# A change to a kernel

A Trainium2 kernel in raw Bass for eight cores. Each change is traced through the code before it is run; then its result is given, and at the end why.

## The inputs

From the reference program:

~~~python
kernel_name = 'mk_conv_attn_hybrid_d2_conv_nchw96_83e6d9'
~~~

The reference program's inputs, by name, type and shape, before any split over the cores:

~~~text
x: float32 [8, 96, 56, 56]
L0_conv_w_qkv: float32 [288, 96]
L0_conv_b_qkv: float32 [288]
L0_conv_w_dm: float32 [49, 64, 7, 7]
L0_conv_b_dm: float32 [49]
L0_conv_bias_table: float32 [49, 3]
L0_conv_w_proj: float32 [96, 96]
L0_conv_b_proj: float32 [96]
L1_attn_Wqkv: float32 [96, 288]
L1_attn_bqkv: float32 [288]
L1_attn_Wff: float32 [96, 96]
L1_attn_bff: float32 [96]
L1_ffn_W1: float32 [384, 96]
L1_ffn_b1: float32 [384]
L1_ffn_W2: float32 [96, 384]
L1_ffn_b2: float32 [96]
~~~

## The kernel

This version passes the check below. Parts that the changes do not touch are left out, as marked.

~~~python
import concourse.bass as bass
from concourse import mybir
from contextlib import ExitStack
F32, F32R, BF16 = mybir.dt.float32, mybir.dt.float32r, mybir.dt.bfloat16
F16, F8 = mybir.dt.float16, mybir.dt.float8e5
ALU = mybir.AluOpType
ACT = mybir.ActivationFunctionType
AX = mybir.AxisListType
CORES = 8
C, H, W = 96, 56, 56
N = H * W
NH, HD, WIN = 3, 32, 7
NO = WIN * WIN
PAD = WIN // 2
HP, WP = H + 2 * PAD, W + 2 * PAD
CA = C + 1
ROWS2 = H // 2
ROWP = HP // 2
NP = 7
TILES = 15
# ... lines 21 to 24 left out
ZERO, HALF, TWO, MTWO, ONE, MONE, INF = range(NP)
# ... lines 26 to 32 left out
KH = 2 * HD
# ... lines 34 to 38 left out
T = 4
# ... lines 40 to 42 left out
T = 4
QW = T + WIN - 1
NQ = QW * QW
NB1 = W // T
NB = NB1 * NB1
HB = NB // 2
UNITS = NH * 4
SEG, LEAD = 131, 30
NCH = 7
CP = N // NCH
CB = NB // NCH
SR = CP // W + 2 * PAD
VR = 6
# ... lines 56 to 58 left out
STRIPS = 5
PT = CP // 4
LH, LD = 6, 16
FF = 3
CHAIN = 4
NW = 16
AV = (("value_sum", 0, 0), ("windows", 0, 2), ("windows", 0, 3), ("project", 1), ("tok_split", 2),
      ("value_sum", 0, 1), ("tok_n", 2), ("residual", 1), ("windows", -1, 0), ("value_sum", 0, 2), ("tok_t", 1),
      ("value_sum", 0, 3), ("windows", -1, 1), ("gram", 2))
# ... lines 68 to 86 stand in the diff
        for k in range(NP):
            out.append(("conv", h, k, 0))
            if h or k:
                out.append(("evac", h - (k == 0), (k - 1) % NP))
            out += early.get((h, k), [])
            if h and 1 <= k < 5:
                out.append(("soft_max", 4 * h - 5 + k))
            out += mid.get((h, k), [])
            if GROUPS[k] == 2:
                out.append(("conv", h, k, 1))
            if h == 0 and k + 2 < NP:
                out.append(("w", k + 2))
            ahead = NP * h + k + 2
            if ahead < NP * NH:
                out.append(("qk", *divmod(ahead, NP)))
            if h and 1 <= k < 5:
                out.append(("soft_exp", 4 * h - 5 + k))
            if h and 2 <= k < 6:
                out.append(("probs", 4 * h - 6 + k))
            out += late.get((h, k), [])
            if h == 1 and k == 0:
                out.append(("quantise",))
            elif h and prep < 11:
                out.append(("prep", prep))
# ... lines 111 to 121 stand in the diff
            if 0 <= t < NCH:
                if what == "windows":
                    out += [("windows", t * 7 + q) for q in range(*ZSUB[m[0]]) if t * 7 + q >= 6]
                elif what == "value_sum":
                    out += [("value_sum", t * ZG + m[0])] + ONCE.get(t * ZG + m[0], [])
                else:
                    out.append((what, t, *m))
    out.append(("gram_sum",))
    out += [("chain", c) for c in range(CHAIN)]
    for k in range(NCH + 3):
        for what, behind, *m in SLOT:
            if what == "attn":
                out += [("attn", t) for t in (range(2) if k == 0 else (k + 1,)) if t < NCH]
# ... lines 135 to 138 left out
def build(nc, x_d, w_qkv, b_qkv, w_dm, b_dm, table, w_proj, b_proj, wqkv1, bqkv1, wff, bff,
          w1, b1, w2, b2, out_d):
    ctx = ExitStack()
    with ctx:
        def sb(name, shape, dt=F32):
            return ctx.enter_context(nc.sbuf_tensor(name, shape, dt))
        x_img = x_d.rearrange("b c h w -> (b c) (h w)")
        out_img = out_d.rearrange("b c h w -> (b c) (h w)")
        PS = [ctx.enter_context(nc.psum_tensor(f"bank{b}", [128, 512], F32)) for b in range(8)]
# ... lines 148 to 151 left out
        prep_ps = PS[7]
        win_ps, z_ps = (PS[2], PS[0], PS[1]), PS[6:8]
        proj_ps, tok1_ps, gram_ps = PS[5], PS[3], PS[4]
        tok_t_ps = PS[5]
        token_ps, attn_ps = (PS[3], PS[0]), (PS[6], PS[7])
        hid_ps, y_ps = (PS[5], PS[4], PS[1]), PS[2]
        ident = sb("ident", [128, 128])
        identb = sb("identb", [128, 128], BF16)
        x1 = sb("x1", [C, N])
# ... lines 161 to 174 left out
        wpt = sb("wpt", [C, C])
        ph = sb("ph", [CA, NH, C])
# ... lines 177 to 180 left out
        wqt = sb("wqt", [C, CA])
# ... lines 182 to 185 left out
        w1t = sb("w1t", [C, FF * 128], BF16)
        w2t = sb("w2t", [128, FF, C], BF16)
        b1q = sb("b1q", [128, FF]); b2q = sb("b2q", [C, 1])
        with ExitStack() as conv_ctx:
# ... lines 190 to 192 left out
            pl = conv_ctx.enter_context(nc.sbuf_tensor("pl", [128, NP, PN], F32))
            qkh, qkl = (conv_ctx.enter_context(nc.sbuf_tensor(n, [128, NP, PN], F32R)) for n in ("qkh", "qkl"))
            wch, wcl = (conv_ctx.enter_context(nc.sbuf_tensor(n, [128, 2 * NP - 1, YT * 2 * NO], F32R))
# ... lines 196 to 198 left out
        strips = [sb(f"strip{t}", [CA, NB1 * SR * QW]) for t in range(STRIPS)]
        assert 2 * VR * 4 * 128 * 2 + 2 * NB1 * SR * QW * 4 <= (6 + 4 + 2 + NP) * PN * 4
        z_sb = sb("z_sb", [CA, 2, CB * NH * T * T])
        zx = sb("zx", [128, N])
        xo = sb("xo", [C, 2, CP])
# ... lines 204 to 217 stand in the diff
        s_w1 = ws[:, 384:672].rearrange("p (m c) -> p m c", m=FF)
        s_w2 = ws[0:C, 672:1056]
        s_b1 = ws[:, 1056:1059]
        s_b2 = ws[0:C, 1059:1060]
        s_w1q = ws[:, 1064:1136].bitcast(F8).rearrange("p (m c) -> p m c", m=FF)
        s_w2q = ws[0:C, 1136:1232].bitcast(F8)
        s_b1q = ws[:, 1232:1233].bitcast(F8)[:, 0:FF]
        s_b2q = ws[0:C, 1233:1234].bitcast(F8)[:, 0:1]
        s_w1b = ws[:, 1240:1384].bitcast(BF16).rearrange("p (m c) -> p m c", m=FF)
        s_w2b = ws[0:C, 1384:1576].bitcast(BF16)
        dm_n = KH * WIN
        s_ah = ah[:, :, :].rearrange("p b n -> p (b n)").bitcast(F32)
        s_raw = s_ah[0:NO, 0:dm_n * WIN]
        s_ring = s_ah[0:NO, 0:WSLOTS * KH * (WIN + 2)].rearrange("p (k n) -> p k n", k=WSLOTS)
        s_tap = al[:, :, :].rearrange("p b n -> p (b n)").bitcast(F32)[0:NO, 0:WIN * KH * (WIN + 2)]
# ... lines 233 to 239 stand in the diff
         lt_ok mx_ok sub_ok ex_ok sm_ok rs_ok exw_ok pt_ok ah_ok al_ok
# ... lines 241 to 250 stand in the diff
         lt_ok, mx_ok, sub_ok, ex_ok, sm_ok, rs_ok, exw_ok, pt_ok, ah_ok, al_ok,
# ... lines 252 to 263 stand in the diff
            return NP * h + k
        def raw_bank(n):
            return raw_ps[n] if n < len(raw_ps) else raw_ps[0]
        def conv_bank(gg):
            return conv_ps[gg % 3][0:2 * NO, 0:MN]
        def conv_released(e, gg):
            h, k = divmod(gg, NP)
            if k in KACT:
                e.wait_ge(ev_act, len(KACT) * h + KACT.index(k) + 1)
            else:
                e.wait_ge(ev_free, len(KDVE) * h + KDVE.index(k) + 1)
        def weight(k, grp):
# ... lines 276 to 281 stand in the diff
            if k in (ZERO, INF):
                return s_tap[:, 3 if k == INF else 4 * grp, :]
            return s_ring[:, (2 * (k - HALF) + grp) % WSLOTS, :]
        def combined(k, grp):
            n = (2 * (k - HALF) + grp) % WSLOTS
            return s_ring[:, n:n + 1, KH:KH * (WIN + 1)]
        def wt_bank(k, grp):
            return wt_ps[weight(k, grp) % 2][:, 0:YT * 2 * NO]
        def diagonal(slot, vy):
            flat = exw[:, slot * 2 + vy, 0:T * (SEG + 1)]
            return flat.rearrange("p (x s) -> p x s", s=SEG + 1)[:, :, LEAD:LEAD + WIN * QW]\
                .rearrange("p x (i j) -> p x i j", j=QW)[:, :, :, 0:WIN]
        def unit(g):
            return g // 2 % 2, g // 4, g % 2
        def lt_bank(g):
            return PS[6] if g % 2 and g < UNITS - 2 else PS[3]
# ... lines 298 to 305 left out
            return lt_bank(g) if vy else pt_ps
        def probs_ps(g, vy):
            return probs_bank(g, vy)[0:NQ, 0:T * HB].rearrange("p (b x) -> p b x", x=T)
        def win_v(q):
# ... lines 310 to 315 stand in the diff
                    stages[what](*a)
        block = ctx.enter_context(nc.Block())
        @block.sync
        def _(e):
            for k in range(2):
                e.dma_start(x1[:, k * N // 2:(k + 1) * N // 2], x_img[:, k * N // 2:(k + 1) * N // 2])\
                 .then_inc(x_in[k], 16)
            for dst, src in (
                    (s_qkv, w_qkv.rearrange("(m o) c -> o m c", m=3)),
                    (wqk[C:CA, :, 0:HD], b_qkv[0:C].rearrange("(a h o) -> a h o", a=1, h=NH)),
                    (wqk[C:CA, :, HD:2 * HD], b_qkv[C:2 * C].rearrange("(a h o) -> a h o", a=1, h=NH))):
                e.dma_start(dst, src, allow_slow_non_contiguous=True).then_inc(w_qk_in, 16)
            e.dma_start(s_raw, w_dm.rearrange("o c y x -> o (c y x)")).then_inc(w_dm_in, 16)
            for dst, src in (
# ... lines 330 to 339 left out
                e.dma_start(dst, src, allow_slow_non_contiguous=True).then_inc(w_in, 16)
            def ffn_out(t):
                e.wait_ge(o_ok, t + 1)
                e.dma_start(out_img[:, t * CP:(t + 1) * CP], xo[:, t % 2, :]).then_inc(out_ok[t % 2], 16)
            run({"ffn_out": ffn_out})
            for k in range(2):
                e.wait_ge(out_ok[k], 16 * ((NCH + 1 - k) // 2))
        @block.gpsimd
        def _(e):
            made = [0]
            def const(ins):
                ins.then_inc(const_ok, 1)
                made[0] += 1
                e.wait_ge(const_ok, made[0])
# ... lines 354 to 370 left out
            const(e.memset(bass.AP(pl, INF * PN + TILES - 1, [[NP * PN, 128], [TILES, ROWP]]), 0.0))
            assert made[0] == N_CONST_QK
            const(e.memset(exw[:, :, :], 0.0))
            const(e.tensor_copy(identb[:, :], ident[:, :]))
            const(e.memset(mask[:, :], float(LD) ** -0.5))
            blocks(mask, LD)
            const(e.memset(bfr[0:C, :], 0.0))
            assert made[0] == N_CONST
            e.wait_ge(gn_var2, 1)
# ... lines 380 to 386 stand in the diff
                    e.wait_ge(qk_lo, NP * NH)
# ... lines 388 to 395 stand in the diff
                dst = strip_buf[t % STRIPS].rearrange("p (b y x) -> p b y x", y=SR, x=QW)
                e.tensor_copy(dst, src).then_inc(strip_ok, 1)
                if t == 2:
                    const(e.memset(tok[:, :, :, C:CA], 1.0))
                    const(e.memset(thl[:, 0, :, :, CA:128], 0.0))
                    const(e.memset(thl[:, 1, :, :, CA:128], 0.0))
                    assert made[0] == N_ALL
            def rstd(n):
                e.wait_ge(mv_ok, n + 1)
                e.tensor_scalar(trs[:, n % 2, :], tmv[:, n % 2, :, 1], 1e-5, None, ALU.add).then_inc(eps_ok, 1)
                e.wait_ge(eps_ok, n + 1)
                e.tensor_tensor(trs[:, n % 2, :], trs[:, n % 2, :], mhalf[0:PT, :], ALU.pow).then_inc(trs_ok, 1)
            def tok_split(t):
                e.wait_ge(th_ok, t + 1)
                e.tensor_tensor(thl[:, t % 2, :, 1, 0:CA], tok[:, t % 2, :, :],
                                thl[:, t % 2, :, 0, 0:CA], ALU.subtract).then_inc(tl_ok, 1)
            def ffn_out(t):
                e.wait_ge(y16b_ok, t + 1)
                if t >= 2:
                    e.wait_ge(out_ok[t % 2], 16 * (t // 2))
                e.tensor_tensor(xo[:, t % 2, :], x1[:, t * CP:(t + 1) * CP], y16, ALU.add).then_inc(o_ok, 1)
            run({"strip": strip_part, "tok_t": rstd, "tok_split": tok_split,
# ... lines 418 to 423 stand in the diff
            e.wait_ge(gn_var, 1)
            e.matmul(gn_ps[0:C, 0:1], gmat[:, :], gdv[:, 2:3], start=True, stop=True).then_inc(gn_mm, 1)
            e.wait_ge(const_ok, N_CONST_QK)
# ... lines 427 to 435 stand in the diff
                    e.wait_ge(ring_ok, 1)
                for grp in range(GROUPS[k]):
                    n = weight(k, grp)
                    if n >= 2:
                        e.wait_ge(wcl_ok, n - 1)
                    for yy in range(2 * YT):
# ... lines 442 to 455 stand in the diff
                g = 4 * h + n
                if h == 0:
                    e.wait_ge(wqk_ok, 3)
                    e.wait_ge(gn_var2, 1)
# ... lines 460 to 463 left out
                for f in range(2):
                    last = e.matmul(raw_bank(g)[64 * f:64 * f + 64, 0:(r1 - r0) * WP], wqk[:, h, :],
                                    xp_v[:, 2 * r0 + f:2 * r1:2, :], start=True, stop=True)
                last.then_inc(raw_mm, 1)
            def conv(h, k, part):
                gg = product(h, k)
                if part == 0:
                    if h == 0:
                        e.wait_ge(wcl_ok, weight(k, GROUPS[k] - 1) + 1)
# ... lines 473 to 475 left out
                for y in range(YT):
                    for term, (wt, src) in enumerate(((wch, qkh), (wch, qkl), (wcl, qkh))):
                        rhs = bass.AP(src, k * PN + y * TILES + part, [[NP * PN, 128], [TILES, 2], [2 * TILES, NB1], [1, NB1]])
                        last = e.matmul(conv_bank(gg), wt[:, weight(k, part), y * 2 * NO:(y + 1) * 2 * NO], rhs,
                                        start=(part == 0 and y == 0 and term == 0),
                                        stop=(part == GROUPS[k] - 1 and y == YT - 1 and term == 2))
                if part == GROUPS[k] - 1:
                    last.then_inc(conv_ok, 1)
            def prep(n):
                b = prep_ps
                if n == 0:
                    e.wait_ge(w_in, 16 * NW)
                    e.wait_ge(const_ok, N_CONST)
                else:
                    e.wait_ge(prep_ok, n)
                if n == 0:
                    ins = e.transpose(b[0:C, 0:C], s_proj, ident[0:C, 0:C])
                elif n == 1:
                    ins = e.transpose(b[0:C, 0:CA], wa[:, 0:C], ident[0:CA, 0:CA])
                elif n < 2 + FF:
                    e.wait_ge(quant_ok2, 1)
                    ins = e.transpose(b[0:C, 0:64].bitcast(BF16), s_w1b[:, n - 2, :], identb[:, :])
                elif n < 2 + 2 * FF:
                    m = n - 2 - FF
                    ins = e.transpose(b[:, 0:C // 2].bitcast(BF16), s_w2b[:, m * 128:(m + 1) * 128],
                                      identb[0:C, 0:C])
                else:
                    h = n - 2 - 2 * FF
                    ins = e.matmul(b[0:CA, 0:C], wv[h * HD:(h + 1) * HD, :], wpt[h * HD:(h + 1) * HD, :],
                                   start=True, stop=True)
                ins.then_inc(prep_pe, 1)
            def soft_max(g):
                e.wait_ge(lg_ok, LAST_LG * (g // 4 + 1))
                e.wait_ge(ev_free, len(KDVE) * (g // 4 + 1))
                if g == UNITS - 1:
                    e.wait_ge(al_ok, 2 * g)
                elif g >= 2:
                    e.wait_ge(al_ok, 2 * g - 2)
                for x in range(T):
                    last = e.transpose(lt_bank(g)[0:HB, x * 2 * NO:(x + 1) * 2 * NO], lg_v(g, x),
                                       ident[0:2 * NO, 0:2 * NO])
                last.then_inc(lt_ok, 1)
            def probs(g):
                e.wait_ge(exw_ok, g + 1)
                if g:
                    e.wait_ge(al_ok, 2 * g - 1)
                for vy in range(2):
                    o0 = LEAD - QW * (2 * (g % 2) + vy)
                    for px in range(T):
                        o = px * SEG + o0
                        last = e.transpose(probs_bank(g, vy)[0:NQ, px:T * (HB - 1) + px + 1:T],
                                           exw[:, g % 2 * 2 + vy, o:o + NQ], ident[0:HB, 0:HB])
                    last.then_inc(pt_ok, 1)
            def windows(q):
# ... lines 530 to 532 left out
                if q == 0:
                    e.wait_ge(raw_ok, 4 * NH)
# ... lines 535 to 540 left out
                for b in range(4):
                    by, bx = (4 * q + b) // NB1 - 2 * t, (4 * q + b) % NB1
                    o = (bx * SR + T * by) * QW
                    last = e.transpose(win_ps[q % 3][0:NQ, b * CA:(b + 1) * CA],
                                       strip_buf[t % STRIPS][:, o:o + NQ], ident[0:CA, 0:CA])
                last.then_inc(win_ok, 1)
            def value_sum(zg):
# ... lines 548 to 550 left out
                e.wait_ge(al_ok, 2 * UNITS if 4 * q1 > HB else 2 * UNITS - 4)
                if zg >= 2:
                    e.wait_ge(z_ok, zg - 1)
                else:
                    e.wait_ge(prep_ok, 11)
                for q in range(q0, q1):
                    for b in range(4):
                        blk = 4 * q + b
                        o = (blk - 4 * q0) * NH * T * T
                        for n, (a, v) in enumerate(((ah, vh), (al, vh), (ah, vl))):
                            last = e.matmul(z_ps[zg % 2][:, o:o + NH * T * T], v[:, q % VR, b, :],
                                            a[0:NQ, blk, :], start=(n == 0), stop=(n == 2))
                last.then_inc(z_mm, 1)
            def project(t):
# ... lines 565 to 568 left out
                for h in range(NH):
                    last = e.matmul(proj_ps[0:C, 0:CP], ph[:, h, :], zv[:, :, h * T * T:(h + 1) * T * T],
                                    start=(h == 0), stop=(h == NH - 1))
                last.then_inc(proj_ok, 1)
            def to_tokens(bank, t):
                for k in range(4):
                    last = e.transpose(bank[0:PT, k * C:(k + 1) * C],
                                       x1[:, t * CP + k * PT:t * CP + (k + 1) * PT], ident[0:C, 0:C])
                return last
            def tok_transpose(t):
                e.wait_ge(x1_ok, t + 1)
                e.wait_ge(tok_ok, t)
                e.wait_ge(al_ok, 2 * UNITS)
                to_tokens(tok1_ps, t).then_inc(tok_t, 1)
            def gram(t):
                e.wait_ge(x1_ok, min(t + 2, NCH))
# ... lines 585 to 589 left out
                for k in range(4):
                    for n, (a, b) in enumerate(((0, 0), (0, 1), (1, 0))):
                        last = e.matmul(gram_ps[:, 0:CA], thl[:, t % 2, k, a, :], thl[:, t % 2, k, b, 0:CA],
                                        start=(t == 0 and k == 0 and n == 0),
                                        stop=(t == NCH - 1 and k == 3 and n == 2))
                last.then_inc(gram_ok, 1)
            def chain(c):
                if c == 0:
                    e.wait_ge(gs_ok, 1)
                    e.wait_ge(xt_t, NCH)
                else:
                    e.wait_ge(chain_ok, c)
                lhs, rhs, m = ((gs, wa[:, 2 * C:3 * C], CA), (t_m, wa[:, C:2 * C], C),
                               (kv, wf[:, :], C), (wqt[:, :], r_m, CA))[c]
                e.matmul(hid_ps[0][0:m, 0:C], lhs, rhs, start=True, stop=True).then_inc(chain_mm, 1)
            def attn(t):
                e.wait_ge(chain_ok, CHAIN)
                e.wait_ge(t1_ok, max(t - 1, 0))
                e.matmul(attn_ps[t % 2][0:C, 0:CP], m_m[:, :], zx[0:CA, t * CP:(t + 1) * CP],
                         start=True, stop=True).then_inc(attn_mm, 1)
            def ln2(t):
                e.wait_ge(t1_ok, t + 1)
# ... lines 612 to 621 stand in the diff
                    e.wait_ge(xq_ok, t + 1)
                    for m in range(FF):
                        if t:
                            e.wait_ge(h16_ok, FF * (t - 1) + m + 1)
                        e.matmul(hid_ps[m][:, 0:CP], w1t[:, m * 128:(m + 1) * 128], xq[t % 2], start=True, stop=True)\
                         .then_inc(hid_mm, 1)
            def ffn_out(t):
                e.wait_ge(h8_ok, FF * (t + 1))
                e.wait_ge(y16_ok, t)
                for m in range(FF):
# ... lines 632 to 638 stand in the diff
        @block.scalar
        def _(e):
            def copy(out, in_):
                return e.activation(out, in_, ACT.Copy)
# ... lines 643 to 654 stand in the diff
                    scaled(wch[:, weight(k, grp), :], wt_bank(k, grp), GSCALE[k]).then_inc(wch_ok, 1)
            def raw(h, n):
                g = 4 * h + n
                e.wait_ge(raw_mm, g + 1)
                if h and n == 0:
                    e.wait_ge(xf_ok, XF_OPS * (h - 1) + XF_READY[ONE] - 1)
                r0, r1 = RAW[n]
                src = bass.AP(raw_bank(g), 0, [[512, 128], [1, 6], [WP, r1 - r0], [T, TILES]])
                copy(dx[:, :, r0 * TILES:r1 * TILES].rearrange("p s (r n) -> p s r n", n=TILES), src)\
                    .then_inc(raw_ok, 1)
            def qk(h, k):
                gg = product(h, k)
                e.wait_ge(xf_ok, XF_OPS * h + XF_READY[k])
                if h:
                    e.wait_ge(conv_ok, gg - NP + 1)
                copy(qkh[:, k, :], pl[:, k, :]).then_inc(qk_hi, 1)
            def evac(h, k):
                if k in KACT:
                    e.wait_ge(conv_ok, product(h, k) + 1)
                    e.wait_ge(ev_ok, LAST_EV * h)
                    if k == ONE:
                        e.wait_ge(ev_free, len(KDVE) * h + 1)
                    slot = {ZERO: 0, HALF: 1, TWO: 2, ONE: 2}[k]
                    copy(ev[:, slot, :], conv_bank(product(h, k))).then_inc(ev_act, 1)
            def quantise():
# ... lines 680 to 685 stand in the diff
            def probs(g):
                if g == 0:
                    e.wait_ge(wcl_ok, 2 * NP - 1)
                for vy in range(2):
                    e.wait_ge(pt_ok, 2 * g + vy + 1)
                    copy(probs_v(ah, g, vy), probs_ps(g, vy)).then_inc(ah_ok, 1)
            def windows(q):
                e.wait_ge(win_ok, q + 1)
                if q == 0:
                    e.wait_ge(const_ok, N_WIN)
                if q >= VR:
                    e.wait_ge(z_mm, group_of_quad(q - VR) + 1)
                copy(vh[:, q % VR, :, 0:CA], win_v(q)).then_inc(vh_ok, 1)
            def value_sum(zg):
# ... lines 700 to 703 left out
                n0, n1 = (4 * NH * T * T * b for b in ZSUB[sub])
                copy(z_sb[:, t % 2, n0:n1], z_ps[zg % 2][0:CA, 0:n1 - n0]).then_inc(z_ok, 1)
            def tok_split(t):
                e.wait_ge(tok_ok, t + 1)
                if t >= 2:
                    e.wait_ge(gram_ok, t - 1)
                else:
                    e.wait_ge(const_ok, N_ALL)
                copy(thl[:, t % 2, :, 0, 0:CA], tok[:, t % 2, :, :]).then_inc(th_ok, 1)
# ... lines 713 to 727 stand in the diff
                e.wait_ge(h8_ok, max(f - 1, 0))
                h = h16[:, f % 2, :]
                copy(h, hid_ps[m][:, 0:CP]).then_inc(h16_ok, 1)
                if m < FF - 1:
                    e.wait_ge(h16_ok, f + 1)
                    e.activation(h, h, ACT.Relu, bias=b1q[:, m:m + 1]).then_inc(h16b_ok, 1)
            def ffn_out(t):
# ... lines 735 to 742 stand in the diff
            e.memset(s_tap.rearrange("p k (y c) -> p k y c", c=KH)[:, :, 0:WIN + 2:WIN + 1, :], 0.0).then_inc(dm_pad_ok, 1)
            for k in range(NCH):
                if k in (0, NCH // 2):
                    e.wait_ge(x_in[k // 3], 16)
                last = e.bn_stats(gst[:, k, :], x1[:, k * CP:(k + 1) * CP])
            last.then_inc(gst_ok, 1)
# ... lines 749 to 753 left out
            e.tensor_tensor(gdv[:, 1:2], gmv[:, 0:1], gdv[:, 0:1], ALU.subtract).then_inc(gn_mean, 1)
# ... lines 755 to 760 left out
            e.wait_ge(w_qk_in, 16 * 3)
            e.tensor_scalar(wqk[C:CA, :, 0:HD], wqk[C:CA, :, 0:HD], scale, None, ALU.mult).then_inc(wqk_ok, 1)
            e.wait_ge(wqk_pe, 1)
            e.tensor_scalar(wqk[0:C, :, 0:HD], PS[6][0:C, 0:C].rearrange("p (h o) -> p h o", h=NH), scale,
                            None, ALU.mult).then_inc(wqk_ok, 1)
            e.wait_ge(wqk_pe, 2)
            e.tensor_copy(wqk[0:C, :, HD:2 * HD], PS[7][0:C, 0:C].rearrange("p (h o) -> p h o", h=NH))\
             .then_inc(wqk_ok, 1)
            e.wait_ge(gn_rs, 1)
# ... lines 770 to 775 stand in the diff
                    e.wait_ge(comb_ok, mixes[0])
                mixes[0] += 1
                e.scalar_tensor_tensor(out, a, by, b, ALU.mult, ALU.add).then_inc(comb_ok, 1)
            def combine(k):
# ... lines 780 to 786 stand in the diff
                    e.wait_ge(ring_ok, 1)
                elif 2 * (k - HALF) >= WSLOTS:
                    e.wait_ge(wt_pe, weight(k - WSLOTS // 2, 1) + 1)
                mixed(combined(k, 0), mix(1, 2), by, mix(0, 1))
                mixed(combined(k, 1), tap(5, 6), by, mix(2, 3))
                assert mixes[0] == COMB_READY[k]
            def weights_low(k):
                for grp in range(GROUPS[k]):
                    n = weight(k, grp)
                    e.wait_ge(wch_ok, n + 1)
                    e.scalar_tensor_tensor(wcl[:, n, :], wt_bank(k, grp), GSCALE[k], wch[:, n, :].bitcast(F32),
                                           ALU.mult, ALU.subtract).then_inc(wcl_ok, 1)
            steps = [0]
            def stepped(out, a, by, b):
# ... lines 801 to 803 left out
                e.scalar_tensor_tensor(out, a, by, b, ALU.mult, ALU.add).then_inc(xf_ok, 1)
            def flat(t, a, b):
                return t[:, a:b, :].rearrange("p s n -> p (s n)")
            def transform(h, step):
                if h:
                    e.wait_ge(qk_lo, NP * (h - 1) + XF_FREE[step])
# ... lines 810 to 831 left out
            def bias():
                e.wait_ge(w_in, 16 * NW)
                e.tensor_scalar(bo[:, :], bo[:, :], bdm[:, 0:1], None, ALU.add).then_inc(bias_ok, 1)
            def quantise():
                e.wait_ge(w_in, 16 * NW)
                e.tensor_copy(s_w1q, s_w1, saturate=False)
                e.tensor_copy(s_w2q, s_w2, saturate=False)
                e.tensor_copy(s_b1q, s_b1, saturate=False)
                e.tensor_copy(s_b2q, s_b2, saturate=False).then_inc(quant_ok, 1)
                e.wait_ge(quant_ok, 1)
                e.tensor_copy(s_w1b, s_w1q)
# ... lines 843 to 862 stand in the diff
            def evac(h, k):
                if k not in KDVE:
                    return
                m = conv_bank(product(h, k))
# ... lines 867 to 870 left out
                e.wait_ge(conv_ok, product(h, k) + 1)
                if k == MTWO:
                    e.wait_ge(ev_act, len(KACT) * h + 3)
                    e.tensor_tensor(c, e2, m, ALU.add).then_inc(ev_ok, 1)
                    e.tensor_tensor(d, e2, m, ALU.subtract).then_inc(ev_free, 1)
# ... lines 876 to 878 left out
                    e.scalar_tensor_tensor(v1, d, 4.0, eh, ALU.mult, ALU.add).then_inc(ev_ok, 1)
                    e.wait_ge(ev_ok, n0 + 2)
                    e.tensor_tensor(v0, v0, e0, ALU.add).then_inc(ev_ok, 1)
                    e.scalar_tensor_tensor(c, c, 16.0, eh, ALU.mult, ALU.add).then_inc(ev_ok, 1)
                    e.wait_ge(ev_ok, n0 + 3)
                    e.scalar_tensor_tensor(d, d, 64.0, eh, ALU.mult, ALU.add).then_inc(ev_ok, 1)
                elif k == MONE:
# ... lines 886 to 889 left out
                    e.scalar_tensor_tensor(e1, e1, bh, m, ALU.add, ALU.subtract).then_inc(ev_free, 1)
                    e.wait_ge(lt_ok, 4 * h)
                    e.wait_ge(comb_ok, COMB_READY[MONE])
# ... lines 893 to 895 left out
                    e.scalar_tensor_tensor(lg[:, 1, :], v1, 0.5, e1, ALU.mult, ALU.add).then_inc(lg_ok, 1)
                    e.scalar_tensor_tensor(lg[:, 2, :], c, 0.25, a, ALU.mult, ALU.add).then_inc(lg_ok, 1)
                    e.scalar_tensor_tensor(d, d, 0.125, e1, ALU.mult, ALU.add).then_inc(ev_ok, 1)
# ... lines 899 to 901 left out
            def soft_max(g):
# ... lines 903 to 909 left out
            def soft_exp(g):
# ... lines 911 to 915 left out
                if g == 0:
                    e.wait_ge(const_ok, N_CONST)
                e.wait_ge(pt_ok, max(2 * g - 2, 0))
                for vy in range(2):
                    last = e.tensor_tensor(
# ... lines 921 to 923 left out
                last.then_inc(exw_ok, 1)
            def probs(g):
                for vy in range(2):
                    e.wait_ge(ah_ok, 2 * g + vy + 1)
                    e.tensor_tensor(probs_v(al, g, vy), probs_ps(g, vy), probs_v(ah, g, vy), ALU.subtract)\
                     .then_inc(al_ok, 1)
            def windows(q):
# ... lines 931 to 933 left out
            def residual(t):
                e.wait_ge(proj_ok, t + 1)
                e.wait_ge(xb_ok, 1)
                for br in range(2):
# ... lines 938 to 940 left out
                    last = e.tensor_tensor(rows, pv, rows, ALU.add)
                last.then_inc(x1_ok, 1)
            def token_stats(n, bank):
                for k in range(4):
                    last = e.bn_stats(tst[:, n % 2, k, :], bank[0:PT, k * C:(k + 1) * C])
                last.then_inc(st_ok, 1)
                e.wait_ge(st_ok, n + 1)
                for k in range(4):
                    last = e.bn_aggr(tmv[:, n % 2, k, :], tst[:, n % 2, k, :])
                last.then_inc(mv_ok, 1)
            def normalise(n, bank, out, done, **kw):
                e.wait_ge(trs_ok, n + 1)
                for k in range(4):
                    last = e.tensor_scalar(out[:, k, 0:C], bank[0:PT, k * C:(k + 1) * C], tmv[:, n % 2, k, 0:1],
                                           trs[:, n % 2, k:k + 1], ALU.subtract, ALU.mult, **kw)
                last.then_inc(done, 1)
# ... lines 957 to 964 left out
            def gram_sum():
                e.wait_ge(gram_ok, NCH)
                e.tensor_copy(gs, gram_ps[0:CA, 0:CA]).then_inc(gs_ok, 1)
            def chain(c):
                e.wait_ge(chain_mm, c + 1)
                b = hid_ps[0]
                if c == 0:
                    ins = e.tensor_copy(t_m, b[0:CA, 0:C])
                elif c == 1:
                    ins = e.tensor_tensor(kv, b[0:C, 0:C], mask[:, :], ALU.mult)
                elif c == 2:
                    ins = e.tensor_copy(r_m, b[0:C, 0:C])
                else:
                    ins = e.tensor_tensor(m_m[:, :], b[0:CA, 0:C], bfr[:, :], ALU.add)
                ins.then_inc(chain_ok, 1)
            def attn(t):
                e.wait_ge(attn_mm, t + 1)
                v = x1[:, t * CP:(t + 1) * CP]
                e.tensor_tensor(v, attn_ps[t % 2][0:C, 0:CP], v, ALU.add).then_inc(t1_ok, 1)
            def ln2(t):
# ... lines 985 to 992 stand in the diff
                if m == 0 and t >= 2:
                    e.wait_ge(y_mm, t - 1)
                if m == FF - 1:
                    e.wait_ge(h16_ok, f + 1)
                if m < FF - 1:
                    e.wait_ge(h16b_ok, (FF - 1) * t + m + 1)
                else:
                    e.tensor_scalar(h, h, b1q[:, m:m + 1], 0.0, ALU.add, ALU.max).then_inc(h16c_ok, 1)
                    e.wait_ge(h16c_ok, t + 1)
                e.tensor_copy(h8[:, t % 2, m, :], h, saturate=False).then_inc(h8_ok, 1)
# ... lines 1003 to 1009 stand in the diff
_INS = ["x", "L0_conv_w_qkv", "L0_conv_b_qkv", "L0_conv_w_dm", "L0_conv_b_dm", "L0_conv_bias_table",
        "L0_conv_w_proj", "L0_conv_b_proj", "L1_attn_Wqkv", "L1_attn_bqkv", "L1_attn_Wff", "L1_attn_bff",
        "L1_ffn_W1", "L1_ffn_b1", "L1_ffn_W2", "L1_ffn_b2"]
def kernel(**inputs):
# ... lines 1014 to 1018 left out
    for name in _INS:
        a = np.ascontiguousarray(inputs[name])
        for core in range(CORES):
            maps[core][f"in_{name}"] = a[core:core + 1] if name == "x" else a
        shape = maps[0][f"in_{name}"].shape
        args.append(nc.dram_tensor(f"in_{name}", shape, mybir.dt.from_np(a.dtype), kind="ExternalInput").ap())
    args.append(nc.dram_tensor("out_0", (1, C, H, W), F32, kind="ExternalOutput").ap())
# ... lines 1026 to 1028 left out
~~~

## The check

Each version is built for the chip and then run in the instruction-level simulator with its race detector on. The run must end, and the outputs must be finite and agree with the reference within bounds. A version can fail by a data race, a semaphore race, a deadlock, NaN or inf, wrong values, a read of memory that it has not written, or a refusal by the build. The simulator fills memory that was never written with NaN and refuses most reads of bytes that still belong to an earlier tile.

## Change 1, to the kernel above

~~~diff
--- before.py
+++ after.py
@@ -68,19 +68,19 @@
 ONCE = {0: [("soft_max", UNITS - 2)], 1: [("soft_exp", UNITS - 2)], 2: [("probs", UNITS - 2)],
         3: [("soft_max", UNITS - 1)], 4: [("soft_exp", UNITS - 1), ("strip", 5)], 6: [("probs", UNITS - 1)],
         8: [("strip", 6)]}
-SLOT = (("ln2_n", 1), ("attn", 0), ("hidden", 2, 0), ("ln2", 0), ("q_bf16", 1), ("hidden", 2, 1),
+SLOT = (("ln2_n", 1), ("attn", 0), ("hidden", 2, 0), ("ln2", 0), ("hidden", 2, 1),
         ("hidden", 2, 2), ("ffn_out", 3), ("xq", 1), ("ffn_bias", 3))
 def group_of_quad(q):
     return q // 7 * ZG + (q % 7) // 2
 def order():
-    out = [("spin", 0, 18), ("single",), ("w", ZERO)] + [("raw", 0, n) for n in range(4)]
-    out += [("xf", 0, 0), ("qk", 0, 0), ("comb", HALF), ("w", HALF), ("qk", 0, 1), ("comb", TWO)]
-    early = {(0, 0): [("xf", 0, 1)], (0, 1): [("xf", 0, 2)], (0, 2): [("xf", 0, 3)], (0, 5): [("xf", 1, 0)],
+    out = [("single",), ("w", ZERO)] + [("raw", 0, n) for n in range(4)]
+    out += [("xf", 0, 0), ("qk", 0, 0), ("comb", HALF)]
+    early = {(0, 0): [("w", HALF), ("qk", 0, 1), ("comb", TWO), ("xf", 0, 1)], (0, 1): [("xf", 0, 2)], (0, 2): [("xf", 0, 3)], (0, 5): [("xf", 1, 0)],
              (1, 0): [("xf", 1, 1)], (1, 5): [("xf", 2, 0)], (2, 0): [("xf", 2, 1)]}
     late = {(0, 0): [("comb", MTWO)], (0, 1): [("comb", ONE)], (0, 2): [("comb", MONE), ("bias",)],
             (0, 3): [("raw", 1, 1)], (0, 4): [("raw", 1, 3)], (1, 1): [("xf", 1, 2)], (1, 2): [("raw", 2, 1)],
             (1, 3): [("raw", 2, 3), ("xf", 1, 3)], (2, 1): [("xf", 2, 2)], (2, 3): [("xf", 2, 3)],
-            (2, 4): [("strip", 0), ("strip", 1)]}
+            (2, 4): [("strip", t) for t in range(4)]}
     mid = {(0, 3): [("raw", 1, 0)], (0, 4): [("raw", 1, 2)], (1, 2): [("raw", 2, 0)], (1, 3): [("raw", 2, 2)]}
     prep = 0
     for h in range(NH):
@@ -111,11 +111,11 @@
                 prep += 1
     out += [("turn", 0), ("windows", 0)]
     out += [("evac", NH - 1, INF)]
-    out += [("strip", t) for t in range(2, 5)]
+    out.append(("strip", 4))
     g = UNITS - 4
-    out += [("turn", 1), ("turn", 2), ("spin", 1, 8), ("soft_max", g), ("soft_max", g + 1), ("windows", 1),
-            ("spin", 1, 16), ("soft_exp", g), ("turn", 3), ("probs", g), ("windows", 2), ("soft_exp", g + 1),
-            ("turn", 4), ("windows", 3), ("probs", g + 1), ("turn", 5), ("windows", 4), ("windows", 5)]
+    out += [("turn", 1), ("turn", 2), ("spin", 3), ("soft_max", g), ("soft_max", g + 1), ("spin", 6), ("soft_exp", g),
+            ("soft_exp", g + 1), ("turn", 3), ("spin", 3), ("probs", g), ("windows", 1), ("probs", g + 1),
+            ("windows", 2), ("turn", 4), ("windows", 3), ("turn", 5), ("windows", 4), ("windows", 5)]
     for k in range(NCH + 2):
         for what, behind, *m in AV:
             t = k - behind
@@ -204,14 +204,14 @@
         tok = sb("tok", [PT, 2, 4, CA])
         thl = sb("thl", [PT, 2, 4, 2, 128], F16)
         q8 = sb("q8", [PT, 4, C], F8)
-        qb = sb("qb", [PT, 4, C], BF16)
+        zn = sb("zn", [PT, 4, C])
         h16 = sb("h16", [128, 2, CP], F16)
         h8 = sb("h8", [128, 2, FF, CP], F8)
         strip_buf = [t[:, :] for t in strips]
         s0, s1 = strip_buf[0], strip_buf[1]
         gs, t_m = s0[:, 0:CA], s0[:, CA:CA + C]
         kv, r_m = (s0[0:C, CA + k * C:CA + (k + 1) * C] for k in (1, 2))
-        xq = [s1[0:C, k * CP // 2:(k + 1) * CP // 2].bitcast(BF16) for k in range(2)]
+        xq = [s1[0:C, k * CP // 4:(k + 1) * CP // 4].bitcast(F8) for k in range(2)]
         y16 = s1[0:C, CP:CP + CP // 2].bitcast(F16)
         s_qkv = ws[0:C, 0:3 * C].rearrange("p (m c) -> p m c", m=3)
         s_proj = ws[0:C, 288:384]
@@ -233,7 +233,7 @@
         s_tap = s_tap.rearrange("p (k n) -> p k n", k=WIN)
         s_mix = lg[0:NO, :, :].rearrange("p x n -> p (x n)")[:, 0:3 * dm_n].rearrange("p (k n) -> p k n", k=3)
         names = """
-         x_in0 x_in1 w_dm_in w_qk_in w_in const_ok dm_pad_ok wqk_pe wqk_ok wt_pe wch_ok wcl_ok tap_ok ring_ok comb_ok
+         x_in0 x_in1 w_dm_in w_qk_in w_in const_ok dm_pad_ok wqk_pe wqk_ok wt_pe wch_ok wcl_ok tap_ok tapd_ok ring_ok comb_ok
          quant_ok quant_ok2 prep_pe prep_ok bias_ok
          gst_ok gn_st gn_mm gn_mean gn_var gn_var2 geps_ok gn_rs xn_ok xb_ok raw_mm raw_ok xf_ok
          qk_hi qk_lo conv_ok ev_act ev_free ev_ok lg_ok
@@ -241,10 +241,10 @@
          strip_ok win_ok vh_ok vl_ok z_mm z_ok proj_ok x1_ok
          tok_t st_ok mv_ok eps_ok trs_ok tok_ok th_ok tl_ok gram_ok xt_t
          gs_ok chain_mm chain_ok
-         attn_mm t1_ok t1_t q8_ok qb_ok xq_t xq_ok
+         attn_mm t1_ok t1_t zn_ok q8_ok xq_t xq_ok
          hid_mm h16_ok h16b_ok h16c_ok h8_ok y_mm y16_ok y16b_ok o_ok out_ok0 out_ok1"""
         S = {n: ctx.enter_context(nc.semaphore(n)) for n in names.split()}
-        (x_in0, x_in1, w_dm_in, w_qk_in, w_in, const_ok, dm_pad_ok, wqk_pe, wqk_ok, wt_pe, wch_ok, wcl_ok, tap_ok, ring_ok, comb_ok,
+        (x_in0, x_in1, w_dm_in, w_qk_in, w_in, const_ok, dm_pad_ok, wqk_pe, wqk_ok, wt_pe, wch_ok, wcl_ok, tap_ok, tapd_ok, ring_ok, comb_ok,
          quant_ok, quant_ok2, prep_pe, prep_ok, bias_ok,
          gst_ok, gn_st, gn_mm, gn_mean, gn_var, gn_var2, geps_ok, gn_rs, xn_ok, xb_ok, raw_mm, raw_ok, xf_ok,
          qk_hi, qk_lo, conv_ok, ev_act, ev_free, ev_ok, lg_ok,
@@ -252,12 +252,13 @@
          strip_ok, win_ok, vh_ok, vl_ok, z_mm, z_ok, proj_ok, x1_ok,
          tok_t, st_ok, mv_ok, eps_ok, trs_ok, tok_ok, th_ok, tl_ok, gram_ok, xt_t,
          gs_ok, chain_mm, chain_ok,
-         attn_mm, t1_ok, t1_t, q8_ok, qb_ok, xq_t, xq_ok,
+         attn_mm, t1_ok, t1_t, zn_ok, q8_ok, xq_t, xq_ok,
          hid_mm, h16_ok, h16b_ok, h16c_ok, h8_ok, y_mm, y16_ok, y16b_ok, o_ok, out_ok0, out_ok1) = \
             [S[n] for n in names.split()]
         out_ok, x_in = (out_ok0, out_ok1), (x_in0, x_in1)
         N_CONST_GN, N_CONST_QK, N_CONST, N_WIN, N_ALL = 3, 9, 15, 17, 20
         xp_v = xp[:, :].rearrange("p (r c) -> p r c", c=WP)
+        x1_high = x1[:, 0:512].bitcast(BF16).rearrange("p (n two) -> p n two", two=2)[:, :, 1]
         x1_rows = x1[:, :].rearrange("p (r c) -> p r c", c=W)
         XN_ROWS = ((0, 32), (32, H))
         def product(h, k):
@@ -276,6 +277,10 @@
             return 2 * k + grp
         def tap(x0, x1):
             return s_tap[:, x0:x1, KH:KH * (WIN + 1)]
+        def tap_src(x0, x1, step):
+            return s_raw.rearrange("p (c y x) -> p x y c", y=WIN, x=WIN)[:, x0:x1:step]
+        def tap_dst(x0, x1, step):
+            return s_tap.rearrange("p x (y c) -> p x y c", c=KH)[:, x0:x1:step, 1:WIN + 1, :]
         def mix(n0, n1):
             return s_mix[:, n0:n1, :]
         def turned(k, grp):
@@ -310,6 +315,8 @@
             return win_ps[q % 3][0:NQ, 0:4 * CA].rearrange("p (b c) -> p b c", c=CA)
         def strip_wait(e, t):
             e.wait_ge(strip_ok, t + 1)
+        def xq_bank(t):
+            return token_ps[t % 2][0:C, 0:CP].rearrange("p (k n) -> p k n", k=4)
         def run(stages):
             for what, *a in ORDER:
                 if what in stages:
@@ -380,7 +387,8 @@
             e.tensor_scalar(gdv[:, 3:4], gdv[:, 3:4], 1e-5, None, ALU.add).then_inc(geps_ok, 1)
             e.wait_ge(geps_ok, 1)
             e.tensor_tensor(gdv[:, 3:4], gdv[:, 3:4], mhalf[0:C, 0:1], ALU.pow).then_inc(gn_rs, 1)
-            e.wait_ge(tap_ok, 3)
+            e.wait_ge(tap_ok, 2)
+            e.wait_ge(tapd_ok, 1)
             e.memset(s_ring.rearrange("p k (y c) -> p k y c", c=KH)[:, :, 0:WIN + 2:WIN + 1, :], 0.0).then_inc(ring_ok, 1)
             def strip_part(t):
                 if t == 0:
@@ -388,8 +396,10 @@
                     const(e.memset(vh[:, :, :, CA:128], 0.0))
                     const(e.memset(vl[:, :, :, CA:128], 0.0))
                     assert made[0] == N_WIN
-                elif 1 < t < STRIPS:
-                    e.wait_ge(al_ok, 2 * UNITS - 4)
+                elif t in (2, 3):
+                    e.wait_ge(conv_ok, NP * (NH - 1) + (1 if t == 2 else 5))
+                elif t == 4:
+                    e.wait_ge(al_ok, 2 * UNITS)
                 elif t >= STRIPS:
                     e.wait_ge(win_ok, 7 * (t - STRIPS + 1))
                 src = bass.AP(xp, 2 * T * t * WP, [[HP * WP, CA], [T, NB1], [WP, SR], [1, QW]])
@@ -418,6 +428,14 @@
                  "ln2": lambda t: rstd(NCH + t), "ffn_out": ffn_out})
         @block.tensor
         def _(e):
+            def spin(count, bank):
+                for n in range(count):
+                    e.matmul(bank[:, 0:512], x1_high[:, 0:128], x1_high[:, 0:512], start=True, stop=True)
+            def spin_seam(count):
+                e.wait_ge(prep_ok, 11)
+                spin(count, prep_ps)
+            e.wait_ge(x_in0, 16)
+            spin(7, tok1_ps)
             e.wait_ge(const_ok, N_CONST_GN)
             e.wait_ge(gn_st, 1)
             e.matmul(gn_ps[0:C, 0:1], gmat[:, :], gmv[:, 0:1], start=True, stop=True).then_inc(gn_mm, 1)
@@ -427,9 +445,13 @@
             e.wait_ge(w_qk_in, 16 * 3)
             for m in range(2):
                 e.transpose(PS[6 + m][0:C, 0:C], s_qkv[:, m, :], ident[0:C, 0:C]).then_inc(wqk_pe, 1)
+            spin(6, tok1_ps)
             def weights(k):
                 if k in (ZERO, INF):
-                    e.wait_ge(tap_ok, 1 if k == ZERO else 2)
+                    if k == ZERO:
+                        e.wait_ge(tap_ok, 1)
+                    else:
+                        e.wait_ge(tapd_ok, 1)
                     e.wait_ge(dm_pad_ok, 1)
                 else:
                     e.wait_ge(comb_ok, COMB_READY[k])
@@ -442,14 +464,6 @@
                         last = e.transpose(wt_bank(k, grp)[:, yy * NO:(yy + 1) * NO],
                                            turned(k, grp)[:, yy * KH:yy * KH + 2 * KH], ident[0:NO, 0:NO])
                     last.then_inc(wt_pe, 1)
-            def spin(late, count):
-                if late:
-                    e.wait_ge(prep_ok, 11)
-                else:
-                    e.wait_ge(const_ok, N_CONST)
-                for n in range(count):
-                    e.matmul((prep_ps if late else tok1_ps)[:, 0:256], identb[:, :], ident[:, :].bitcast(BF16),
-                             start=True, stop=True)
             def turn(q):
                 windows(q)
             def raw(h, n):
@@ -612,10 +626,9 @@
                 e.wait_ge(xq_ok, max(t - 1, 0))
                 to_tokens(token_ps[t % 2], t).then_inc(t1_t, 1)
             def xq_part(t):
-                e.wait_ge(qb_ok, t + 1)
+                e.wait_ge(q8_ok, t + 1)
                 for k in range(4):
-                    last = e.transpose(token_ps[t % 2][0:C, k * PT // 2:(k + 1) * PT // 2].bitcast(BF16),
-                                       qb[:, k, :], identb[0:PT, 0:PT])
+                    last = e.matmul(xq_bank(t)[:, k, :], q8[:, k, :], identb[0:PT, 0:PT], start=True, stop=True)
                 last.then_inc(xq_t, 1)
             def hidden(t, part):
                 if part == 0:
@@ -632,7 +645,7 @@
                     last = e.matmul(y_ps[0:C, 0:CP], w2t[:, m, :], h8[:, t % 2, m, :],
                                     start=(m == 0), stop=(m == FF - 1))
                 last.then_inc(y_mm, 1)
-            run({"spin": spin, "turn": turn, "w": weights, "raw": raw, "conv": conv, "prep": prep, "soft_max": soft_max, "probs": probs,
+            run({"spin": spin_seam, "turn": turn, "w": weights, "raw": raw, "conv": conv, "prep": prep, "soft_max": soft_max, "probs": probs,
                  "windows": lambda q: windows(q) if q >= VR else None, "value_sum": value_sum, "project": project,
                  "tok_t": tok_transpose, "gram": gram, "chain": chain,
                  "attn": attn, "ln2": ln2, "xq": xq_part, "hidden": hidden, "ffn_out": ffn_out})
@@ -643,12 +656,9 @@
             def scaled(out, in_, by):
                 return e.activation(out, in_, ACT.Copy, scale=by)
             def single():
-                src = s_raw.rearrange("p (c y x) -> p x y c", y=WIN, x=WIN)
-                dst = s_tap.rearrange("p x (y c) -> p x y c", c=KH)[:, :, 1:WIN + 1, :]
                 e.wait_ge(w_dm_in, 16)
-                copy(dst[:, 0:5:4], src[:, 0:5:4]).then_inc(tap_ok, 1)
-                copy(dst[:, 1:4], src[:, 1:4]).then_inc(tap_ok, 1)
-                copy(dst[:, 5:7], src[:, 5:7]).then_inc(tap_ok, 1)
+                copy(tap_dst(0, 5, 4), tap_src(0, 5, 4)).then_inc(tap_ok, 1)
+                copy(tap_dst(5, 7, 1), tap_src(5, 7, 1)).then_inc(tap_ok, 1)
             def weights_high(k):
                 for grp in range(GROUPS[k]):
                     e.wait_ge(wt_pe, weight(k, grp) + 1)
@@ -680,6 +690,20 @@
                 e.wait_ge(w_in, 16 * NW)
                 e.wait_ge(xn_ok, len(XN_ROWS))
                 e.activation(x1[:, :], x1[:, :], ACT.Identity, bias=bp[:, 0:1]).then_inc(xb_ok, 1)
+            def prep(n):
+                e.wait_ge(prep_pe, n + 1)
+                b = prep_ps
+                if n == 0:
+                    ins = copy(wpt[:, :], b[0:C, 0:C])
+                elif n == 1:
+                    ins = copy(wqt[:, :], b[0:C, 0:CA])
+                elif n < 2 + FF:
+                    ins = copy(w1t[:, (n - 2) * 128:(n - 1) * 128], b[0:C, 0:64].bitcast(BF16))
+                elif n < 2 + 2 * FF:
+                    ins = copy(w2t[:, n - 2 - FF, :], b[:, 0:C // 2].bitcast(BF16))
+                else:
+                    ins = copy(ph[:, n - 2 - 2 * FF, :], b[0:CA, 0:C])
+                ins.then_inc(prep_ok, 1)
             def soft_max(g):
                 e.wait_ge(sub_ok, g + 1)
                 e.activation(ex[:, g % 2, :, :], ex[:, g % 2, :, :], ACT.Exp).then_inc(ex_ok, 1)
@@ -713,15 +737,11 @@
             def gram(t):
                 e.wait_ge(gram_ok, t + 1)
                 copy(zx[0:CA, t * CP:(t + 1) * CP], tok_t_ps[0:CA, 0:CP]).then_inc(xt_t, 1)
-            def q_bf16(t):
-                e.wait_ge(q8_ok, t + 1)
-                e.wait_ge(xq_t, t)
-                copy(qb[:, :, :], q8[:, :, :]).then_inc(qb_ok, 1)
             def xq_part(t):
                 e.wait_ge(xq_t, t + 1)
                 if t >= 2:
                     e.wait_ge(hid_mm, FF * (t - 1))
-                copy(xq[t % 2], token_ps[t % 2][0:C, 0:CP // 2].bitcast(BF16)).then_inc(xq_ok, 1)
+                e.activation(xq[t % 2].rearrange("p (k n) -> p k n", k=4), xq_bank(t), ACT.Copy, saturate=False).then_inc(xq_ok, 1)
             def hidden(t, m):
                 f = FF * t + m
                 e.wait_ge(hid_mm, f + 1)
@@ -735,8 +755,8 @@
                 e.wait_ge(y_mm, t + 1)
                 e.wait_ge(o_ok, t)
                 copy(y16, y_ps[0:C, 0:CP]).then_inc(y16_ok, 1)
-            run({"single": single, "w": weights_high, "raw": raw, "qk": qk, "evac": evac, "quantise": quantise, "soft_max": soft_max, "probs": probs,
-                 "windows": windows, "value_sum": value_sum, "tok_split": tok_split, "gram": gram, "q_bf16": q_bf16,
+            run({"single": single, "w": weights_high, "raw": raw, "qk": qk, "evac": evac, "quantise": quantise, "prep": prep, "soft_max": soft_max, "probs": probs,
+                 "windows": windows, "value_sum": value_sum, "tok_split": tok_split, "gram": gram,
                  "xq": xq_part, "hidden": hidden, "ffn_out": ffn_out})
         @block.vector
         def _(e):
@@ -770,6 +790,9 @@
             for r0, r1 in XN_ROWS:
                 e.tensor_scalar(xp_v[0:C, PAD + r0:PAD + r1, PAD:PAD + W], x1_rows[:, r0:r1, :], gdv[:, 0:1],
                                 gdv[:, 3:4], ALU.subtract, ALU.mult).then_inc(xn_ok, 1)
+            def single():
+                e.wait_ge(w_dm_in, 16)
+                e.tensor_copy(tap_dst(1, 4, 1), tap_src(1, 4, 1)).then_inc(tapd_ok, 1)
             mixes = [0]
             def mixed(out, a, by, b):
                 if mixes[0]:
@@ -780,7 +803,8 @@
                 first, by = {HALF: (0.25, 0.5), TWO: (4.0, 2.0), MTWO: (4.0, -2.0), ONE: (1.0, 1.0),
                              MONE: (1.0, -1.0)}[k]
                 if k in (HALF, TWO, ONE):
-                    e.wait_ge(tap_ok, 3)
+                    e.wait_ge(tap_ok, 2)
+                    e.wait_ge(tapd_ok, 1)
                     mixed(mix(0, 2), tap(2, 4), first, tap(0, 2))
                     mixed(mix(2, 3), tap(6, 7), first, tap(4, 5))
                 if k == HALF:
@@ -843,20 +867,6 @@
                 e.tensor_copy(b1q[:, :], s_b1q)
                 e.tensor_copy(b2q[:, :], s_b2q)
                 e.tensor_copy(s_w2b, s_w2q).then_inc(quant_ok2, 1)
-            def prep(n):
-                e.wait_ge(prep_pe, n + 1)
-                b = prep_ps
-                if n == 0:
-                    ins = e.tensor_copy(wpt[:, :], b[0:C, 0:C])
-                elif n == 1:
-                    ins = e.tensor_copy(wqt[:, :], b[0:C, 0:CA])
-                elif n < 2 + FF:
-                    ins = e.tensor_copy(w1t[:, (n - 2) * 128:(n - 1) * 128], b[0:C, 0:64].bitcast(BF16))
-                elif n < 2 + 2 * FF:
-                    ins = e.tensor_copy(w2t[:, n - 2 - FF, :], b[:, 0:C // 2].bitcast(BF16))
-                else:
-                    ins = e.tensor_copy(ph[:, n - 2 - 2 * FF, :], b[0:CA, 0:C])
-                ins.then_inc(prep_ok, 1)
             def qk(h, k):
                 e.wait_ge(qk_hi, product(h, k) + 1)
                 e.tensor_tensor(qkl[:, k, :], pl[:, k, :], qkh[:, k, :].bitcast(F32), ALU.subtract).then_inc(qk_lo, 1)
@@ -985,8 +995,17 @@
                 e.wait_ge(t1_t, t + 1)
                 token_stats(NCH + t, token_ps[t % 2])
             def ln2_n(t):
-                e.wait_ge(qb_ok, t)
-                normalise(NCH + t, token_ps[t % 2], q8[:, :, :], q8_ok, saturate=False)
+                bank = token_ps[t % 2][0:PT, 0:4 * C].rearrange("p (k c) -> p k c", c=C)
+                e.wait_ge(trs_ok, NCH + t + 1)
+                e.wait_ge(q8_ok, t)
+                n = (NCH + t) % 2
+                e.tensor_tensor(zn[:, :, :], bank, tmv[:, n, :, 0].unsqueeze(2).to_broadcast([PT, 4, C]), ALU.subtract)\
+                 .then_inc(zn_ok, 1)
+                e.wait_ge(zn_ok, t + 1)
+                e.wait_ge(xq_t, t)
+                e.tensor_tensor(q8[:, :, :], zn[:, :, :], trs[:, n, :].unsqueeze(2).to_broadcast([PT, 4, C]), ALU.mult,
+                                saturate=False)\
+                 .then_inc(q8_ok, 1)
             def hidden(t, m):
                 f = FF * t + m
                 h = h16[:, f % 2, :]
@@ -1003,7 +1022,7 @@
             def ffn_bias(t):
                 e.wait_ge(y16_ok, t + 1)
                 e.tensor_scalar(y16, y16, b2q[:, 0:1], None, ALU.add).then_inc(y16b_ok, 1)
-            run({"comb": combine, "w": weights_low, "xf": transform, "bias": bias, "quantise": quantise, "prep": prep, "qk": qk,
+            run({"single": single, "comb": combine, "w": weights_low, "xf": transform, "bias": bias, "quantise": quantise, "qk": qk,
                  "evac": evac, "soft_max": soft_max, "soft_exp": soft_exp, "probs": probs, "windows": windows,
                  "residual": residual, "tok_t": tok_transpose, "tok_n": tok_n, "gram_sum": gram_sum, "chain": chain,
                  "attn": attn, "ln2": ln2, "ln2_n": ln2_n, "hidden": hidden, "ffn_bias": ffn_bias})
~~~

### Trace

1. Hunks in order.
- SLOT drops `q_bf16`. ORDER drops the early spin, moves `w HALF`, `qk 0 1`, `comb TWO` into early (0,0), and issues strips 0..3 at late (2,4), strip 4 after the last evac. The seam is reordered.
- Buffers: `qb` becomes `zn`; `xq` becomes F8.
- Semaphores: `tapd_ok` and `zn_ok` are added, `qb_ok` goes.
- Helpers `x1_high`, `tap_src`, `tap_dst`, `xq_bank`.
- GpSimd: the ring memset waits `tap_ok` 2 and `tapd_ok` 1. Strips 2 and 3 wait `conv_ok`, strip 4 waits `al_ok` 24.
- TensorE: new spins on PS[3] and PS[7]; `xq_part` becomes a matmul with identity.
- ScalarE: two tap copies, `prep` gained, F8 `xq` copy.
- VectorE: tap copy gained, `prep` lost, `ln2_n` rewritten.

2. Early spins. `e.wait_ge(x_in0, 16)` covers columns 0..1567 of `x1`; `x1_high` reads the upper bf16 half of columns 0..511, a [96, 512] view with step 2. The output is 128 partitions by 512 fp32, one bank. Could `activation(x1[:, :]...)` overwrite it during the second spin? ScalarE reaches that only after `wait_ge(wt_pe, ...)` in `weights_high`, incremented by TensorE work issued after the spin; the Trainium skill (TensorE) says matmuls complete in program order. Closed for `x1`.

3. Taps. ScalarE writes x = 0, 4 and then 5, 6; VectorE writes 1..3. ZERO reads 0 and 4 after `tap_ok` 1; INF reads 3 after `tapd_ok` 1. The ring overlays `s_raw`, and its memset waits for both tap copies on ScalarE and the one on VectorE. The combines wait likewise. Closed.

4. Moved `w HALF`. `conv(0,0,0)` needs `wcl_ok` ≥ weight(0,1)+1 = 2, from `w ZERO`, which is still ahead. VectorE keeps comb HALF, w HALF, qk, comb TWO in that order. No cycle.

5. `prep` on ScalarE. n runs 0..10, so 11 increments; TensorE waits `prep_ok` n before reusing PS[7], and the copy waits `prep_pe` n+1. `spin_seam` waits 11, so PS[7] is no longer being read by those copies. z_ps[1] follows on the same TensorE queue. Closes as far as the printed banks go; `pt_ps` is left out.

6. Token path. `zn` is written after `q8_ok` t, so the previous product has finished reading it. `q8` is written after `xq_t` t, so the previous matmuls are done. The matmul into `xq_bank(t)` waits `q8_ok` t+1, which follows `zn_ok`, hence the bank read is over. 4 × 112 = 448 fp32 fit the bank. `xq` slices are 112 fp32 words = 448 F8 bytes each, below `y16` at CP. A reuse at t ≥ 2 waits `hid_mm`. F8 beside BF16 already occurs in `ffn_out` (w2t with h8). Closed, apart from the builder's acceptance of the `saturate` arguments, which the printed lines cannot settle.

7. Strip 4 waits `al_ok` 24. Does GpSimd block something needed for that? probs(11) comes with value_sum 6. With four value-sum parts per strip that is AV trip k = 1, before `tok_t` of strip 0, the first `rstd`. Windows of strip 4 come later. No deadlock.

8. Strips 2 and 3: bytes per partition. `conv_ctx` is closed before `strips`, so the later buffers reuse its space; the assert on `(6 + 4 + 2 + NP) * PN * 4` relies on that. The largest address of a `rhs` fits PN = 31 × 15 = 465 (PN's own line is left out). Counted without padding, the 19 planes end at 35340, `qkh` at 48360, `qkl` at 61380. With vh and vl 12288 and a strip 14·14·10·4 = 7840, strip 2 is 27968..35808 and strip 3 is 35808..43648.
Strip 2 ends in `qkh` plane 0, and waits `conv_ok` 14+1: product (2,0) has read it. Strip 3 ends in plane 4 of `qkh` (1860 bytes each), and waits 14+5 = 19. Both thresholds are exact, and `pl` itself is covered by `wait_ge(qk_lo, NP * NH)`. The strip copies close.

9. The same call has more writes. Inside `if t == 2:` stand `const(e.memset(tok[:, :, :, C:CA], 1.0))` and two memsets of `thl`. Before the change strip 2 waited `al_ok` 20, which lies after every convolution. What do `tok` and `thl` overlay now that the wait is `conv_ok` 15?
After strip 4 ends at 51488: `z_sb` 2·28·48·4 = 10752 gives 62240, `zx` 12544 gives 74784, `xo` 3584 gives 78368. `tok` is the very next line: 78368..81472. `thl` is 81472..85568.
Counted without padding, `wch` begins at 61380. YT is 4 from the nine tap rows and the `2 * YT` transposes, so a weight slot is 4·98·4 = 1568 bytes and, again without padding, 13 slots end at 81764; `wcl` follows to 102148. Modest padding, or a modest buffer in the left-out lines, does not move `tok` and `thl` clear of that 40 KB.

10. Bytes, counted without padding. Column 96 of `tok` lands at 78752 + 388j, j = 0..7, that is 78752..81468. Slot 11 of `wch` is 78628..80196 and slot 12 is 80196..81764. The first `thl` pad is 81666..81728, also slot 12; later pads fall in `wcl` slots 0..2. `tok` covers partitions 0..111, while the weights use 128 partitions. The bytes really meet.

11. Readers still to come. `weight(k, grp)` is 2k + grp, so product (2,5) part 1 reads slot 11 and (2,6) reads slot 12. The memsets follow `conv_ok` ≥ 15 and strip 0's `qk_lo` ≥ 21. The latter comes through qk(2,6), issued at h = 2, k = 4; ScalarE has by then waited `conv_ok` 17 for evac TWO, and VectorE 18 for evac MTWO. So product (2,3) may be taken as done, which clears the `wcl` slots 0..2. Nothing covers (2,5) or (2,6): even strip 3's wait of 19 stops at (2,4) and stands after the memsets.
In the other direction, `conv` waits on weights, planes and bank releases, and no printed wait there names `const_ok`. The GpSimd memset and the TensorE weight read have no edge either way. This does not close.

12. Consequence. Time spent copying strips 0..2 may delay the memsets past the reads, but no semaphore makes it so. If they land early, weights become 1.0 or 0 and the last head's logits are wrong. A detector of unordered accesses meets the SBUF overlap in `wch` first.

13. Weighing. Taps, token path, spins and strip 4 close on their waits. The fault that remains is the `tok`/`thl` initialisation carried forward with strip 2, against `wch` slots 11 and 12 still to be read by products (2,5) and (2,6). The layout is inferred from the stack reuse the assert expresses, with wide margin. The forecast is a data race in SBUF, with wrong values as the lesser alternative.

Verdict before the run: it fails with a data race (chance of passing: 9 in 100).

### Result

The version failed with a data race.

~~~text
RaceCondition: Single-core race (core 0)
WRITE(tok) without proper synchronization with prior op READ(wch) which is PE instruction #690, but this WRITE is only synchronized with PE instructions through #655.
Prior Instruction I-1082 :  PE Matmult out=[dt.float32@bank1_set:[[512, 98], [1, 392]]] in=[dt.float32r@qkl_set+2326:[[3255, 128], [15, 2], [30, 14], [1, 14]], dt.float32r@wch_set+4312:[[5096, 128], [1, 98]]] start_tensor_calc=False stop_tensor_calc=False tile_size=(128, 128) tile_position=(0, 0) 
Current Instruction I-142 :  PL Memset out=[dt.float32@tok_set+96:[[776, 112], [97, 8]]] mode=Const constant=1065353216  update:S[const_ok]++1
~~~

## Trying a fix

Steps 9 to 11 found this fault. The detector's `tok_set+96` memset meets `wch_set+4312`, slot 11 at 392 words each, read by TensorE #690 for product (2,5), while GpSimd is ordered only through #655. The initialisation needs `conv_ok` 21, and waiting after strip 3 leaves that copy early.

~~~diff
--- before.py
+++ after.py
@@ -406,5 +406,6 @@
                 dst = strip_buf[t % STRIPS].rearrange("p (b y x) -> p b y x", y=SR, x=QW)
                 e.tensor_copy(dst, src).then_inc(strip_ok, 1)
-                if t == 2:
+                if t == 3:
+                    e.wait_ge(conv_ok, NP * NH)
                     const(e.memset(tok[:, :, :, C:CA], 1.0))
                     const(e.memset(thl[:, 0, :, :, CA:128], 0.0))
~~~

All 21 products have then finished, so no read of `wch` or `wcl` remains under `tok` or `thl`; the weight writes precede those products. The constants keep their order and reach 20. No convolution waits for them, and `tok_split` comes much later, so no cycle appears. The early strip copies keep their thresholds. What remains is a second fault in the left-out layout, the seam or the rewritten token path, which looks less likely than a pass. Chance of passing: 86 in 100.

The patched version passed the check.

The pass confirms that the memsets, once ordered after all 21 products, race with nothing the check sees; the patched version was not run on a chip. The patch cures the fault. It gives up the initialisation after strip 2, while strips 0 to 3 keep their early copies. Strip 4 is not ordered behind anything new: its own wait for `al_ok` 24 needs head 2's softmax and so already follows every product. The place after that wait would have served the memsets too. That the writes lie clear of all other live buffers rests on left-out lines.

## Why change 1 failed

A write over reused bytes needs an edge from their last read; the rule comes from the message and the code. Before the change the call's wait for `al_ok` `2 * UNITS - 4` = 20 protected the memsets, since it needs head 2's softmax.

On a chip nothing orders the engines either: an early memset would put 1.0 into live weights, and the Trainium skill's overview calls unsynchronised access to the same memory a real hazard. Chip timing: not run.

The trace in hindsight. Steps 9 to 11 decided it, and they hold. The reuse of `conv_ctx` and the absence of padding were inferred past left-out lines; the result settles that the bytes overlap. Step 5 left `pt_ps` open, step 6 the builder's view of `saturate`, and step 7 took four parts per strip from an unseen `ZG`. The patched version's pass shows that none of these made the check fail. No second fault was named; step 11's (2,6) conflict on slot 12 shares this cause, and the patch removes it.

To carry over. When a wait inside a helper is weakened for one buffer, list every other write that the same call makes, and check each one's reused bytes against readers still running.
